# A change to a kernel

A Trainium2 kernel in Tile for eight cores. Each change is traced through the code before it is run; then its result is given, and at the end why.

## The inputs

From the reference program:

~~~python
kernel_name = 'mk_hybrid_d1_jaxref_r8_36182b'
~~~

The reference program's inputs, by name, type and shape, before any split over the cores:

~~~text
L0_attn_a_x: bfloat16 [2, 2048, 128]
L0_attn_a_Wq: bfloat16 [128, 128]
L0_attn_a_bq: bfloat16 [128]
L0_attn_a_Wk: bfloat16 [128, 128]
L0_attn_a_bk: bfloat16 [128]
L0_attn_a_Wv: bfloat16 [128, 128]
L0_attn_a_bv: bfloat16 [128]
L0_attn_a_Wo: bfloat16 [128, 128]
L0_attn_a_bo: bfloat16 [128]
L0_attn_b_W_up: bfloat16 [128, 128]
L0_attn_b_W_v: bfloat16 [128, 128]
L0_attn_b_W_proj: bfloat16 [128, 128]
L0_attn_b_identity: bfloat16 [128]
L0_attn_b_W_scan_raw: bfloat16 [128, 128]
L0_ffn_Wg: bfloat16 [128, 16]
L0_ffn_w1: bfloat16 [16, 128, 512]
L0_ffn_w2: bfloat16 [16, 512, 128]
~~~

## The kernel

This version passes the check below. Parts that the changes do not touch are left out, as marked.

~~~python
import numpy as np
import concourse.bass as bass
import concourse.tile as tile
from concourse import mybir
F32 = mybir.dt.float32
F16 = mybir.dt.float16
BF16 = mybir.dt.bfloat16
ALU = mybir.AluOpType
ACTF = mybir.ActivationFunctionType
AX = mybir.AxisListType
P = 128
CAP = 96
NE = 16
NS = NE * CAP
GROUP = [list(range(8))]
PAD = 64
BIG = 2040.0
def input_shard_spec():
    return {"L0_attn_a_x": ("core_a", None, None)}
def _polar_coeffs(l, n):
    out, u = [], 1.0
    for _ in range(n):
        if l / u >= 1 - 5e-6:
            c = ((15 / 8) / u, (-10 / 8) / u**3, (3 / 8) / u**5)
        else:
            q, r = (3 * l + u) / 4, (l + 3 * u) / 4
            for _ in range(100):
                A = np.array([[l, l**3, l**5, 1], [q, q**3, q**5, -1], [r, r**3, r**5, 1], [u, u**3, u**5, -1]])
# ... lines 29 to 32 left out
        out.append(tuple(float(v) for v in c))
        l = c[0] * l + c[1] * l**3 + c[2] * l**5
        u = 2 - l
    return out
def kernel(tc, ins, outs):
    K(tc, ins, outs).run()
class K:
    def __init__(self, tc, ins, outs):
        self.tc, self.nc, self.out = tc, tc.nc, outs[0]
        self.i = {k.replace("L0_", ""): v for k, v in ins.items()}
    def const(self, arr, name, dt, eng=None):
        nc = self.nc
        t = self.cp.tile(list(arr.shape), dt, name=name)
        np_dt = {F32: np.float32, F16: np.float16, BF16: mybir.dt.np(BF16) if hasattr(mybir.dt, "np") else None}[dt]
        if dt == BF16:
            import ml_dtypes
            np_dt = ml_dtypes.bfloat16
        d = nc.inline_tensor(np.ascontiguousarray(arr.astype(np_dt)), name="c_" + name)
        (eng or nc.sync).dma_start(out=t[:], in_=d[:])
        return t
    def core_const(self, arr, name, dt, idx):
        import ml_dtypes
        nc = self.nc
        t = self.cp.tile(list(arr.shape[1:]), dt, name=name)
        np_dt = {F32: np.float32, F16: np.float16, BF16: ml_dtypes.bfloat16}[dt]
        a2 = np.ascontiguousarray(arr.astype(np_dt).reshape(arr.shape[0], P, -1))
        d = nc.inline_tensor(a2, name="c_" + name)
        o = t[:]
        if len(t.shape) > 2:
            o = o.rearrange({3: "p a b -> p (a b)", 4: "p a b c -> p (a b c)"}[len(t.shape)])
        nc.sync.dma_start(out=o.unsqueeze(1) if False else o, in_=d[bass.ds(idx, 1), :, :].rearrange("o p f -> p (o f)"))
        return t
    def run(self):
        tc, nc = self.tc, self.nc
        pid = nc.partition_id()
        self.pid = pid
        self.j = pid % 4
        with tc.sbuf_pool(name="const", bufs=1) as self.cp, tc.sbuf_pool(name="persist", bufs=1) as self.pp:
            self.setup()
            self.attention()
            self.ffn(self.x1, "f1", self.x2)
            self.scan()
            self.ffn(self.x3, "f2", self.x4)
            self.store()
    def setup(self):
        nc, tc, i = self.nc, self.tc, self.i
        cp, pp = self.cp, self.pp
        nc.scalar.preload_act_table_set("natural_log_exp_and_others")
        xb = i["attn_a_x"]
        self.epsc = pp.tile([P, 1], F32, name="epsc")
        nc.vector.memset(self.epsc[:], 1e-5)
        self.xo = pp.tile([P, 4, P], BF16, name="xo")
        self.xall = pp.tile([P, 16, P], BF16, name="xall")
        self.wnat = pp.tile([P, 8, P], BF16, name="wnat")
        self.bqk = pp.tile([P, 2], BF16, name="bqk")
        self.bvo = pp.tile([P, 2, P], BF16, name="bvo")
        names = ["attn_a_Wq", "attn_a_Wk", "attn_a_Wv", "attn_a_Wo", "attn_b_W_up", "attn_b_W_v", "attn_b_W_proj", "attn_b_W_scan_raw"]
        eye = np.eye(P)
        xv = xb.rearrange("b (p g j) c -> p g j (b c)", g=4, j=4)
        xr = xb.rearrange("b (k p) c -> p k (b c)", p=P)
        nc.scalar.dma_start(out=self.xall[:, 0:4, :], in_=xr[:, 0:4, :])
        nc.sync.dma_start(out=self.xo[:].unsqueeze(2), in_=xv[:, :, bass.ds(self.j, 1), :])
        self.idb = self.const(eye, "idb", BF16)
        nc.scalar.dma_start(out=self.wnat[:, 0, :], in_=i[names[0]][:, :])
        nc.scalar.dma_start(out=self.wnat[:, 1, :], in_=i[names[1]][:, :])
        self.idh = self.const(eye, "idh", F16)
        nc.sync.dma_start(out=self.bqk[:, 0:1], in_=i["attn_a_bq"][:].rearrange("(p o) -> p o", o=1))
        nc.sync.dma_start(out=self.bqk[:, 1:2], in_=i["attn_a_bk"][:].rearrange("(p o) -> p o", o=1))
        hm = np.zeros((P, 4)); hm[np.arange(P), (np.arange(P) % 32) // 8] = 1
        self.hmask = self.const(hm, "hmask", F32)
        nc.scalar.dma_start(out=self.wnat[:, 2, :], in_=i[names[2]][:, :])
        kk, gg, ppn = np.arange(P)[:, None, None], np.arange(4)[None, :, None], np.arange(8)[None, None, :]
        m = np.stack([(16 * ppn + 4 * gg + jj >= kk).astype(np.float32) for jj in range(4)])
        self.mask = self.core_const(m, "mask", BF16, self.j)
        nc.sync.dma_start(out=self.bvo[:, 0, :], in_=i["attn_a_bv"][:].partition_broadcast(P))
        for q in range(1, 4):
            nc.sync.dma_start(out=self.xall[:, 4 * q:4 * q + 4, :], in_=xr[:, 4 * q:4 * q + 4, :])
        nc.sync.dma_start(out=self.wnat[:, 7, :], in_=i[names[7]][:, :])
        self.idf = self.const(eye, "idf", F32)
        E = np.zeros((P, P))
        for c in range(4):
            E[32 * c + 8, 32 * c:32 * c + 32] = 1
        self.Esum = self.const(E, "Esum", F32)
        hs = np.zeros((P, 16)); hs[np.arange(P), np.arange(P) // 8] = 1
        self.hsum = self.const(hs, "hsum", F32)
        for n in range(3, 7):
            nc.sync.dma_start(out=self.wnat[:, n, :], in_=i[names[n]][:, :])
        nc.sync.dma_start(out=self.bvo[:, 1, :], in_=i["attn_a_bo"][:].partition_broadcast(P))
        self.x1 = pp.tile([P, 4, P], F32, name="x1")
        self.x2 = pp.tile([P, 4, P], F32, name="x2")
        self.x3 = pp.tile([P, 4, P], F32, name="x3")
        self.x4 = pp.tile([P, 4, P], BF16, name="x4")
    def setup_late(self):
        nc, tc, i = self.nc, self.tc, self.i
        cp, pp = self.cp, self.pp
        self.w1 = pp.tile([P, NE, 512], BF16, name="w1")
        self.w2 = pp.tile([P, NE, 4, P], BF16, name="w2")
        for q in range(4):
            nc.gpsimd.dma_start(out=self.w1[:, 4 * q:4 * q + 4, :], in_=i["ffn_w1"][4 * q:4 * q + 4].rearrange("e c f -> c e f"))
            nc.gpsimd.dma_start(out=self.w2[:, 4 * q:4 * q + 4], in_=i["ffn_w2"][4 * q:4 * q + 4].rearrange("e (k f) d -> f e k d", f=P))
        wgb = pp.tile([P, NE], BF16, name="wgb")
        nc.sync.dma_start(out=wgb[:], in_=i["ffn_Wg"][:, :])
        self.wg = pp.tile([P, NE], F32, name="wg")
        nc.vector.tensor_copy(out=self.wg[:], in_=wgb[:])
        self.iota_s = self.const(np.broadcast_to(np.arange(NS), (P, NS)), "iota_s", F16, nc.gpsimd)
        self.iota_e = self.const(np.broadcast_to(np.arange(NE), (P, 4, NE)), "iota_e", F32)
        self.iota_k = self.const(np.arange(P)[:, None] + CAP * np.arange(NE)[None, :], "iota_k", F32)
        L = np.triu(np.ones((P, P)), 1)
        self.Lh = self.const(L, "Lh", F16)
        wA = np.zeros((8, 8, P, P)); wB = np.zeros((8, P, 8, 2))
        for c in range(8):
            for r in range(8):
# ... lines 145 to 147 left out
                wB[c, :, r, 1] = (b2 == b and j2 < j)
        eye = np.eye(P)
        self.rA = self.core_const(wA.transpose(0, 2, 1, 3), "rA", F16, self.pid)
        self.rB = self.core_const(wB, "rB", F16, self.pid)
        g = np.arange(P) // 32; d = np.arange(P) % 32
        bo = np.zeros((P, 4)); bo[np.arange(P), g] = 1
        self.bones = self.const(bo, "bones", F16)
        sl = np.zeros((64, 16, P))
        for lm in range(16):
            for gg_ in range(4):
                sl[4 * lm + gg_, lm, 32 * gg_:32 * gg_ + 32] = 1.0 / (lm // 4 + 1)
        self.slm = self.const(sl, "slm", F16)
        sel = np.zeros((P, 4, P))
        for l in range(4):
            sel[32 * l + d, l, np.arange(P)] = 1
        self.sel = self.const(sel, "sel", F16)
        self.bmask = self.const((g[:, None, None] == np.arange(4)[None, :, None]) * np.ones((1, 1, 32)), "bmask", F16)
        def shift(s):
            G, H = np.zeros((P, P)), np.zeros((P, P))
            for gg_ in range(4):
                for dd in range(32):
                    src = gg_ - s
                    if src >= 0:
                        G[32 * src + dd, 32 * gg_ + dd] = 1
                    else:
                        H[32 * (src + 4) + dd, 32 * gg_ + dd] = 1
            return G, H
        self.sh = self.const(np.stack(shift(1) + shift(2), 1), "sh", F16)
        G, H = shift(1)
        sc = np.zeros((4, P, 6, P))
        for jj in range(4):
            for k in range(1, 4):
                sc[jj, :, 2 * k - 2] = eye if jj >= k else G
                sc[jj, :, 2 * k - 1] = 0 if jj >= k else H
        self.shc = self.core_const(sc, "shc", F16, self.j)
        fx = np.ones((4, P, 1)); fx[:2, :32] = 0
        self.fix = self.core_const(fx, "fix", F32, self.j)
        idn = pp.tile([P, 4], BF16, name="idn")
        for gg_ in range(4):
            nc.gpsimd.dma_start(out=idn[32 * gg_:32 * gg_ + 32, :], in_=i["attn_b_identity"][:].rearrange("(l d) -> d l", d=32))
        self.ident = pp.tile([P, 4], F16, name="ident")
        nc.vector.tensor_copy(out=self.ident[:], in_=idn[:])
    def ln(self, pool, x, n, tag, outs):
        nc = self.nc
        st = pool.tile([P, n, 6], F32, name="st_" + tag)
        mv = pool.tile([P, n, 2], F32, name="mv_" + tag)
        rs = pool.tile([P, n], F32, name="rs_" + tag)
        for k in range(n):
            nc.vector.bn_stats(out=st[:, k, :], in_=x[:, k, :])
        for k in range(n):
            nc.vector.bn_aggr(out=mv[:, k, :], in_=st[:, k, :])
        nc.scalar.activation(rs[:], mv[:, :, 1], ACTF.Ln, bias=self.epsc[:])
        nc.scalar.activation(rs[:], rs[:], ACTF.Exp, scale=-0.5)
        for k in range(n):
            for o in outs:
                nc.vector.tensor_scalar(o[:, k, :], x[:, k, :], mv[:, k, 0:1], rs[:, k:k + 1], ALU.subtract, ALU.mult)
    def attention(self):
        nc, tc = self.nc, self.tc
        with tc.sbuf_pool(name="att", bufs=1) as ap, tc.sbuf_pool(name="attp", bufs=4) as ppool:
            self._attention(ap, ppool)
    def _attention(self, ap, ppool):
        nc, tc, pp = self.nc, self.tc, self.pp
        xno = ap.tile([P, 4, P], F16, name="xno")
        xn = ap.tile([P, 16, P], F16, name="xn")
        wT = pp.tile([P, 8, P], BF16, name="wT")
        xnT = ap.tile([P, 16, P], F16, name="xnT")
        xnoT = ap.tile([P, 4, P], F16, name="xnoT")
        kT = ap.tile([P, 2048], F16, name="kT")
        qT = ap.tile([P, 512], F16, name="qT")
        qx = ap.tile([P, 4, 512], F16, name="qx")
        va = ap.tile([P, 16, 16, 10], BF16, name="va")
        wo4 = ap.tile([P, 4, 4, 32], BF16, name="wo4")
        woT = ap.tile([P, 4, P], BF16, name="woT")
        att = ap.tile([P, 4, 512], F16, name="att")
        bqs = ap.tile([P, 2], F32, name="bqs")
        xb = ap.tile([P, 4, P], F32, name="xbo")
        self.wT = wT
        nc.gpsimd.memset(va[:, :, :, 8:9], 1.0)
        nc.gpsimd.memset(wo4[:], 0.0)
        nc.vector.tensor_copy(out=bqs[:], in_=self.bqk[:])
        with tc.psum_pool(name="psx", bufs=1) as pS, tc.psum_pool(name="psm", bufs=2) as pM, \
                tc.manual_schedule(engines={mybir.EngineType.PE}):
            po = [pS.tile([P, 512], F32, name="po%d" % b) for b in range(2)]
            for b in range(2):
                nc.vector.memset(po[b][:], 0.0)
            psv = [pS.tile([P, 2, 512], F32, name="S%d" % b) for b in range(2)]
            def wtrans(n, eng):
                ps = pM.tile([P, 512], BF16, name="ptw", tag="m")
                nc.tensor.transpose(ps[:, 0:P], self.wnat[:, n, :], self.idb[:])
                eng(out=wT[:, n, :], in_=ps[:, 0:P])
            act_copy = lambda out, in_: nc.scalar.copy(out, in_)
            wtrans(0, act_copy)
            wtrans(1, act_copy)
            self.ln(ap, self.xo, 4, "xo", [xno])
            ps = pM.tile([P, 512], F16, name="pto", tag="m")
            for g in range(4):
                nc.tensor.transpose(ps[:, g * P:(g + 1) * P], xno[:, g, :], self.idh[:])
            nc.scalar.copy(xnoT[:].rearrange("p g t -> p (g t)"), ps[:])
            pq = pM.tile([P, 512], F32, name="pq", tag="m")
            nc.tensor.matmul(pq[:], wT[:, 0, :], xnoT[:].rearrange("p g t -> p (g t)"), start=True, stop=True)
            nc.vector.tensor_scalar(qT[:], pq[:], bqs[:, 0:1], float(8 ** -0.5), ALU.add, ALU.mult)
            for s in range(4):
                nc.vector.tensor_scalar(qx[:, s, :], qT[:], self.hmask[:, s:s + 1], None, ALU.mult)
            wtrans(2, act_copy)
            def chunk_ln(q):
                self.ln(ap, self.xall[:, 4 * q:4 * q + 4, :], 4, "xa%d" % q, [xn[:, 4 * q:4 * q + 4, :]])
            def chunk_pe(q):
                ps = pM.tile([P, 512], F16, name="pta", tag="m")
                for k in range(4):
                    nc.tensor.transpose(ps[:, k * P:(k + 1) * P], xn[:, 4 * q + k, :], self.idh[:])
                if q == 0:
                    nc.scalar.copy(xnT[:, 4 * q:4 * q + 4, :].rearrange("p g t -> p (g t)"), ps[:])
                else:
                    nc.vector.tensor_copy(out=xnT[:, 4 * q:4 * q + 4, :].rearrange("p g t -> p (g t)"), in_=ps[:])
            def chunk_kv(q):
                pk = pM.tile([P, 512], F32, name="pk", tag="m")
                nc.tensor.matmul(pk[:], wT[:, 1, :], xnT[:, 4 * q:4 * q + 4, :].rearrange("p g t -> p (g t)"), start=True, stop=True)
                nc.vector.tensor_scalar(kT[:, 512 * q:512 * q + 512], pk[:], bqs[:, 1:2], None, ALU.add)
                pv = pM.tile([P, 4, P], F32, name="pv", tag="m")
                for k in range(4):
                    nc.tensor.matmul(pv[:, k, :], xnT[:, 4 * q + k, :], wT[:, 2, :], start=True, stop=True)
                nc.vector.tensor_tensor(va[:, 4 * q:4 * q + 4, :, 0:8], pv[:].rearrange("p k (h d) -> p k h d", d=8),
                                        self.bvo[:, 0, :].rearrange("p (h d) -> p h d", d=8).unsqueeze(1).to_broadcast([P, 4, 16, 8]), ALU.add)
            chunk_ln(0)
            chunk_pe(0)
            chunk_kv(0)
            chunk_ln(1)
            self.setup_late()
            steps = []
            for u in range(4):
                sp = u % 2
                for kb in range(16):
                    for ss in ([[2 * sp], [2 * sp + 1]] if kb < 8 else [[2 * sp, 2 * sp + 1]]):
                        steps.append((u, kb, ss))
            ns = len(steps)
            pts = {}
            def emit_S(i):
                u, kb, ss = steps[i]
                pr, S, n = u // 2, psv[i % 2], P - 8 * kb
                for si, s in enumerate(ss):
                    for b in range(2):
                        rg = 2 * pr + b
                        rhs = qx[32 * rg:32 * rg + 32, s, :].rearrange("p (g t) -> p g t", g=4)[:, :, 8 * kb:]
                        nc.tensor.matmul(S[:, b, 4 * n * si:4 * n * (si + 1)].rearrange("p (g t) -> p g t", g=4),
                                         kT[32 * rg:32 * rg + 32, kb * P:(kb + 1) * P], rhs, start=True, stop=True,
                                         tile_position=(32 * rg, 0))
            def emit_exp(i):
                u, kb, ss = steps[i]
                S, n, nh = psv[i % 2], P - 8 * kb, 2 * len(ss)
                pt = ppool.tile([P, 1024], BF16, name="pt", tag="pt")
                ptv = pt[:, 0:nh * 4 * n]
                nc.scalar.activation(ptv.rearrange("p (b f) -> p b f", b=2), S[:, :, 0:4 * n * len(ss)], ACTF.Exp)
                band = ptv.rearrange("p (h g t) -> p h g t", h=nh, g=4)[:, :, :, 0:8]
                nc.vector.tensor_tensor(band, band, self.mask[:].unsqueeze(1).to_broadcast([P, nh, 4, 8]), ALU.mult)
                pts[i] = ptv
            def emit_PV(i):
                u, kb, ss = steps[i]
                pr, sp, nh = u // 2, u % 2, 2 * len(ss)
                ptv = pts.pop(i)
                for si, s in enumerate(ss):
                    for b in range(2):
                        h, c = 4 * (2 * pr + b) + s, 2 * b + (s - 2 * sp)
                        nc.tensor.matmul(po[u % 2][32 * c:32 * c + 9, :].rearrange("p (g t) -> p g t", g=4)[:, :, 8 * kb:],
                                         va[:, kb, h, 0:9], ptv.rearrange("p (h g t) -> p h g t", h=nh, g=4)[:, b * len(ss) + si],
                                         start=(kb == 0), stop=(kb == 15), tile_position=(0, 32 * c), skip_group_check=True)
            def norm(u):
                raw = ppool.tile([P, 512], F32, name="raw", tag="raw", bufs=2)
                nc.vector.tensor_copy(out=raw[:], in_=po[u % 2][:])
                yield
                pb = pM.tile([P, 512], F32, name="pb", tag="m")
                nc.tensor.matmul(pb[:], self.Esum[:], raw[:], start=True, stop=True)
                rc = ppool.tile([P, 512], F32, name="rc", tag="rc", bufs=2)
                nc.vector.reciprocal(rc[:], pb[:])
                nc.vector.tensor_tensor(att[:, u, :], raw[:], rc[:], ALU.mult)
                yield
            def side():
                for q in range(1, 4):
                    chunk_pe(q)
                    yield
                    chunk_kv(q)
                    if q < 3:
                        chunk_ln(q + 1)
                    yield
                    yield
                    yield
                yield from self.polar(ap, pM)
                for u in range(4):
                    pr, sp = u // 2, u % 2
                    for c in range(4):
                        h = 4 * (2 * pr + c // 2) + 2 * sp + c % 2
                        nc.gpsimd.tensor_copy(out=wo4[:, u, c, 0:8], in_=self.wnat[:, 3, 8 * h:8 * h + 8])
                for n in (4, 5, 6):
                    wtrans(n, nc.vector.tensor_copy)
                    yield
                ps = pM.tile([P, 512], BF16, name="ptwo", tag="m")
                for u in range(4):
                    nc.tensor.transpose(ps[:, u * P:(u + 1) * P], wo4[:, u].rearrange("p c d -> p (c d)"), self.idb[:])
                nc.vector.tensor_copy(out=woT[:].rearrange("p u d -> p (u d)"), in_=ps[:])
                nc.gpsimd.tensor_tensor(xb[:], self.xo[:], self.bvo[:, 1, :].unsqueeze(1).to_broadcast([P, 4, P]), ALU.add)
                yield
            gens = [side()]
            emit_S(0)
            emit_S(1)
            for i in range(ns):
                emit_exp(i)
                if i + 2 < ns:
                    emit_S(i + 2)
                emit_PV(i)
                for gen in list(gens):
                    if next(gen, self) is self:
                        gens.remove(gen)
                u = steps[i][0]
                if i + 1 == ns or steps[i + 1][0] != u:
                    gens.append(norm(u))
            for gen in gens:
                for _ in gen:
                    pass
            px = pM.tile([P, 4, P], F32, name="px", tag="m")
            for g in range(4):
                for u in range(4):
                    nc.tensor.matmul(px[:, g, :], att[:, u, g * P:(g + 1) * P], woT[:, u, :], start=(u == 0), stop=(u == 3))
            nc.vector.tensor_tensor(self.x1[:], xb[:], px[:], ALU.add)
    def polar(self, ap, pM):
        nc = self.nc
        X = ap.tile([P, P], F32, name="pX0")
        nc.vector.tensor_copy(out=X[:], in_=self.wnat[:, 7, :])
        ones = ap.tile([P, P], F32, name="pones")
        nc.gpsimd.memset(ones[:], 1.0)
        ps = pM.tile([P, 512], F32, name="pp", tag="m")
        nc.tensor.matmul(ps[:, 0:P], X[:], X[:], start=True, stop=True)
        sq = ap.tile([P, P], F32, name="psq")
        nrm = ap.tile([P, 1], F32, name="pnrm")
        nc.scalar.activation(sq[:], ps[:, 0:P], ACTF.Square, accum_out=nrm[:])
        yield
        ps = pM.tile([P, 512], F32, name="pp", tag="m")
        nc.tensor.matmul(ps[:, 0:1], ones[:], nrm[:], start=True, stop=True)
        sc = ap.tile([P, 1], F32, name="psc")
        nc.scalar.activation(sc[:], ps[:, 0:1], ACTF.Ln)
        nc.scalar.activation(sc[:], sc[:], ACTF.Exp, scale=-0.25)
        Xs = ap.tile([P, P], F32, name="pXs")
        nc.vector.tensor_scalar(Xs[:], X[:], sc[:], None, ALU.mult)
        yield
        ps = pM.tile([P, 512], F32, name="pp", tag="m")
        nc.tensor.transpose(ps[:, 0:P], Xs[:], self.idf[:])
        XT = ap.tile([P, P], F32, name="pXT0")
        nc.vector.tensor_copy(out=XT[:], in_=ps[:, 0:P])
        yield
        X = Xs
        for it, (a, b, c) in enumerate(_polar_coeffs(1e-5, 10)):
            ps = pM.tile([P, 512], F32, name="pp", tag="m")
            nc.tensor.matmul(ps[:, 0:P], X[:], X[:], start=True, stop=True)
            A = ap.tile([P, P], F32, name="pA", tag="pA", bufs=2)
            nc.vector.tensor_copy(out=A[:], in_=ps[:, 0:P])
            aI = ap.tile([P, P], F32, name="paI", tag="paI", bufs=2)
            nc.gpsimd.tensor_scalar(aI[:], self.idf[:], a, None, ALU.mult)
            bA = ap.tile([P, P], F32, name="pbA", tag="pbA", bufs=2)
            nc.vector.scalar_tensor_tensor(bA[:], A[:], b, aI[:], ALU.mult, ALU.add)
            yield
            ps = pM.tile([P, 512], F32, name="pp", tag="m")
            nc.tensor.matmul(ps[:, 0:P], A[:], A[:], start=True, stop=True)
            B = ap.tile([P, P], F32, name="pB", tag="pB", bufs=2)
            nc.vector.scalar_tensor_tensor(B[:], ps[:, 0:P], c, bA[:], ALU.mult, ALU.add)
            yield
            ps = pM.tile([P, 512], F32, name="pp", tag="m")
            nc.tensor.matmul(ps[:, 0:P], XT[:], B[:], start=True, stop=True)
            nc.tensor.matmul(ps[:, P:2 * P], B[:], XT[:], start=True, stop=True)
            XX = ap.tile([P, 2, P], F32, name="pXX", tag="pXX", bufs=2)
            nc.vector.tensor_copy(out=XX[:].rearrange("p a b -> p (a b)"), in_=ps[:, 0:2 * P])
            X, XT = XX[:, 0, :], XX[:, 1, :]
            yield
        Wh = ap.tile([P, P], F16, name="pWh")
        nc.vector.tensor_copy(out=Wh[:], in_=X)
        self.Wb = self.pp.tile([P, 4, 4, P], F16, name="Wb")
        for l in range(4):
            ps = pM.tile([P, 512], F32, name="pp", tag="m")
            nc.tensor.matmul(ps[:, 0:P], self.sel[:, l, :], Wh[:], start=True, stop=True)
            nc.vector.tensor_tensor(self.Wb[:, l].rearrange("p m (g d) -> p m g d", g=4),
                                    ps[:, 0:P].rearrange("p (m d) -> p m d", m=4).unsqueeze(2).to_broadcast([P, 4, 4, 32]),
                                    self.bmask[:].unsqueeze(1).to_broadcast([P, 4, 4, 32]), ALU.mult)
            yield
    def ffn(self, x, tag, xo):
        nc, tc = self.nc, self.tc
        with tc.sbuf_pool(name=tag, bufs=1) as ap, tc.psum_pool(name=tag + "ps", bufs=2) as pM, tc.psum_pool(name=tag + "pg", bufs=2) as pH, tc.psum_pool(name=tag + "py", bufs=2) as pY, tc.psum_pool(name=tag + "po", bufs=1) as pO:
            xn32 = ap.tile([P, 4, P], F32, name="xn32")
            xn16 = ap.tile([P, 4, P], F16, name="xn16")
            self.ln(ap, x, 4, tag, [xn32, xn16])
            pt = pM.tile([P, 512], F32, name="pt", tag="m")
            for g in range(4):
                nc.tensor.transpose(pt[:, g * P:(g + 1) * P], xn32[:, g, :], self.idf[:])
            xT = ap.tile([P, 4, P], F32, name="xT")
            nc.vector.tensor_copy(out=xT[:].rearrange("p g t -> p (g t)"), in_=pt[:])
            pl = pM.tile([P, 4, NE], F32, name="pl", tag="m")
            for g in range(4):
                nc.tensor.matmul(pl[:, g, :], xT[:, g, :], self.wg[:], start=True, stop=True)
            t = lambda nm, dt=F32, sh=(4, NE): ap.tile([P] + list(sh), dt, name=nm)
# ... lines 443 to 472 left out
            pc = pM.tile([P, 4, NE], F32, name="pc", tag="m")
# ... lines 474 to 479 left out
            slot = t("slot", sh=(4,))
            nc.vector.scalar_tensor_tensor(slot[:], idx[:], float(CAP), lp[:], ALU.mult, ALU.add)
            over = t("over", sh=(4,))
            nc.vector.tensor_scalar(over[:], lp[:], float(CAP), 2 * BIG, ALU.is_ge, ALU.mult)
            nc.vector.tensor_tensor(slot[:], slot[:], over[:], ALU.max)
            slh = t("slh", F16, (4,))
            nc.vector.tensor_copy(out=slh[:], in_=slot[:])
            ohs = t("ohs", F16, (4, NS))
            for g in range(4):
                nc.vector.tensor_scalar(ohs[:, g, :], self.iota_s[:], slot[:, g:g + 1], None, ALU.is_equal)
            psb = pM.tile([P, 512], F32, name="psb", tag="m")
            for g in range(4):
                nc.tensor.matmul(psb[0:CAP, g * P:(g + 1) * P], slh[:, g:g + 1].to_broadcast([P, CAP]), self.idh[:], start=True, stop=True)
            slb = ap.tile([CAP, 512], F16, name="slb")
            nc.vector.tensor_copy(out=slb[:], in_=psb[0:CAP, :])
            xg = t("xg", F16, (NS,))
            for c in range(NS // 512):
                pg = pM.tile([P, 512], F32, name="pg", tag="m")
                for g in range(4):
                    nc.tensor.matmul(pg[:], xn16[:, g, :], ohs[:, g, c * 512:(c + 1) * 512], start=(g == 0), stop=(g == 3))
                nc.scalar.copy(xg[:, c * 512:(c + 1) * 512], pg[:])
            ohT = ap.tile([CAP, NE, 512], F16, name="ohT")
            y = ap.tile([CAP, NE, P], F16, name="y")
            for e in range(NE):
                nc.vector.tensor_scalar(ohT[:, e, :], slb[:], self.iota_k[0:CAP, e:e + 1], None, ALU.is_equal)
                ph = pH.tile([P, 4, CAP], F32, name="ph", tag="h")
                for k in range(4):
                    nc.tensor.matmul(ph[:, k, :], self.w1[:, e, k * P:(k + 1) * P], xg[:, e * CAP:(e + 1) * CAP], start=True, stop=True)
                h = ap.tile([P, 4, CAP], F16, name="h", tag="h", bufs=3)
                if e % 2:
                    nc.scalar.activation(h[:], ph[:], ACTF.Relu)
                else:
                    nc.vector.tensor_relu(h[:], ph[:])
                py = pY.tile([P, P], F32, name="py", tag="y")
                for k in range(4):
                    nc.tensor.matmul(py[0:CAP, :], h[:, k, :], self.w2[:, e, k, :], start=(k == 0), stop=(k == 3))
                if e % 2:
                    nc.vector.tensor_copy(out=y[:, e, :], in_=py[0:CAP, :])
                else:
                    nc.scalar.copy(y[:, e, :], py[0:CAP, :])
            wv = t("wv", F16, (8, 2 * 64))
            rv = rcv[:].rearrange("p r f -> p r f")
            nc.vector.tensor_tensor(wv[:, :, 0:64], rv[:, :, 64:128], self.rB[:, :, 0:1].to_broadcast([P, 8, 64]), ALU.mult)
            nc.vector.tensor_tensor(wv[:, :, 64:128], rv[:, :, 0:64], self.rB[:, :, 1:2].to_broadcast([P, 8, 64]), ALU.mult)
            pp_ = pM.tile([P, 4, NE], F32, name="pp_", tag="m")
            for r in range(8):
                nc.tensor.matmul(pp_[:], self.rA[:, r, :], rcv[:, r, 128:144].unsqueeze(1).to_broadcast([P, 4, NE]), start=(r == 0), stop=False)
            for r in range(8):
                for k in range(2):
                    nc.tensor.matmul(pp_[:].rearrange("p g e -> p (g e)"), self.idh[:], wv[:, r, 64 * k:64 * k + 64], start=False, stop=(r == 7 and k == 1))
            gm = t("gm")
            nc.vector.tensor_tensor(gm[:], oh, pp_[:], ALU.mult)
            gl = t("gl", sh=(4,))
            nc.vector.tensor_reduce(gl[:], gm[:], AX.X, ALU.add)
            gv = t("gv", sh=(4,))
            nc.vector.scalar_tensor_tensor(gv[:], gl[:], 256.0, gate[:], ALU.is_lt, ALU.mult)
            po = pO.tile([P, 4, P], F32, name="po")
# ... lines 537 to 540 left out
    def combine(self, sp, ps, L, R, new):
        nc = self.nc
        pV, pB, pN = ps
        t = lambda nm, dt, *sh: sp.tile([P] + list(sh), dt, name=nm, tag=nm)
# ... lines 545 to 549 left out
        psS = pV.tile([P, 512], F32, name="psS", tag="s")
        sc = psS[:, 0:64].rearrange("p (l m g) -> p l m g", l=4, m=4)
        pv = pV.tile([P, 4, P], F32, name="pv", tag="v")
# ... lines 553 to 564 left out
        G = psS[:, 64:128].rearrange("p (a m g) -> p a m g", a=4, m=4)
# ... lines 566 to 575 left out
        S = t("sS", F32, 4, 4)
        nc.vector.tensor_reduce(S[:], e[:].rearrange("p l m g -> p l g m"), AX.X, ALU.add)
        T = t("sT", F32, 4, 4, 16)
# ... lines 579 to 593 left out
        pat = pV.tile([64, 512], F16, name="pat", tag="t")
        nc.tensor.transpose(pat[:, 0:P], at[:].rearrange("p l m g -> p (l m g)"), self.idh[:])
        aT = sp.tile([64, P], F16, name="saT", tag="saT")
        nc.vector.tensor_copy(out=aT[:], in_=pat[:, 0:P])
        pn = pN.tile([P, 4, P], F32, name="pn", tag="n")
        nc.tensor.matmul(pn[:], self.idh[:], L, start=True, stop=False)
        for l in range(4):
            pb = pB.tile([P, 4, P], F32, name="pb", tag="b")
# ... lines 602 to 612 left out
    def scan(self):
        nc, tc, pp = self.nc, self.tc, self.pp
        with tc.sbuf_pool(name="scan", bufs=1) as ap, tc.sbuf_pool(name="scw", bufs=2) as sp:
            st = [ap.tile([P, 4, PAD + P], F16, name="st%d" % k) for k in range(2)]
            for s in st:
                nc.vector.tensor_copy(out=s[:, :, 0:PAD], in_=self.ident[:].unsqueeze(2).to_broadcast([P, 4, PAD]))
            q0 = ap.tile([P, 4, P], F16, name="q0")
            vb = ap.tile([P, 4, P], F16, name="vb")
            qa = ap.tile([P, 8, 4, P], F16, name="qa")
            xn = ap.tile([P, 4, P], F16, name="xns")
            xT = ap.tile([P, 4, P], F16, name="xTs")
            wpx = ap.tile([P, 4, P], F16, name="wpx")
            with tc.psum_pool(name="sc0", bufs=2) as pM:
                self.ln(ap, self.x2, 4, "sc", [xn])
                pt = pM.tile([P, 512], F16, name="pt", tag="t")
# ... lines 628 to 630 left out
                for w, dst in ((4, q0), (5, vb)):
                    pq = pM.tile([P, 4, P], F32, name="pq", tag="q")
# ... lines 633 to 641 left out
                wph = ap.tile([P, P], F16, name="wph")
                nc.vector.tensor_copy(out=wph[:], in_=self.wT[:, 6, :])
                pw = pM.tile([P, 4, P], F32, name="pw", tag="q")
# ... lines 645 to 647 left out
                aa = [None] + [ap.tile([P, 4, P], F16, name="aa%d" % k) for k in (1, 2, 3)]
                for k in (1, 2, 3):
                    src = nc.tensor.snap((self.pid // 4) * 4 + (self.pid + (4 - k)) % 4, min_val=0, max_val=7) if False else (self.pid // 4) * 4 + (self.pid + (4 - k)) % 4
                    qs = qa[:, bass.ds(src, 1), :, :].rearrange("p o l t -> p (o l) t")
                    pa = pM.tile([P, 4, P], F32, name="pa", tag="q")
# ... lines 653 to 656 left out
            with tc.psum_pool(name="scv", bufs=1) as pV, tc.psum_pool(name="scb", bufs=3) as pB, tc.psum_pool(name="scn", bufs=2) as pN:
                ps = (pV, pB, pN)
                q1 = ap.tile([P, 4, P], F16, name="q1")
                q1m = ap.tile([P, 4, P], F16, name="q1m")
                self.combine(sp, ps, aa[1][:], q0[:], q1[:])
                self.combine(sp, ps, aa[3][:], aa[2][:], q1m[:])
                fx = ap.tile([P, 4], F32, name="fx")
# ... lines 664 to 667 left out
                for s in (1, 2):
                    c = st[cur]
                    pl = pN.tile([P, 4, P], F32, name="plf", tag="n")
                    nc.tensor.matmul(pl[:], self.sh[:, 2 * s - 2, :], c[:, :, PAD:], start=True, stop=False)
                    nc.tensor.matmul(pl[:], self.sh[:, 2 * s - 1, :], c[:, :, PAD - 1:PAD + P - 1], start=False, stop=True)
                    lf = sp.tile([P, 4, P], F16, name="lf", tag="lf")
# ... lines 674 to 682 left out
            qv = ap.tile([P, 4, P], F16, name="qv")
            nc.vector.tensor_tensor(qv[:], st[cur][:, :, PAD:], vb[:], ALU.mult)
            with tc.psum_pool(name="scy", bufs=1) as pY:
                for g in range(4):
                    py = pY.tile([P, 512], F32, name="py%d" % g)
# ... lines 688 to 690 left out
    def store(self):
        nc, tc = self.nc, self.tc
        with tc.sbuf_pool(name="fin", bufs=1) as ap:
            ev = ap.tile([P, 8, 512], BF16, name="ev")
            with tc.collective(replica_groups=GROUP, shared_outs=[ev[:]], sems=1) as cc:
                (sem,) = cc.sems
                cc.remote_dma_broadcast_einops(ev[:], self.x4[:].rearrange("p g c -> p (g c)"), remote_sem=sem, repeat="R p f -> S p R f")
                cc.wait_inc(sem, 16, acquire=[ev[:]])
            ov = self.out.rearrange("b (p g j) c -> b j p g c", g=4, j=4)
            for b in range(2):
                for j in range(4):
                    (nc.sync if j % 2 else nc.scalar).dma_start(out=ov[b, j], in_=ev[:, 4 * b + j, :].rearrange("p (g c) -> p g c", g=4))
~~~

## The check

Each version is built for the chip and then run in the instruction-level simulator with its race detector on. The run must end, and the outputs must be finite and agree with the reference within bounds. A version can fail by a data race, a semaphore race, a deadlock, NaN or inf, wrong values, a read of memory that it has not written, or a refusal by the build. The simulator fills memory that was never written with NaN and refuses most reads of bytes that still belong to an earlier tile. Tile gives a tile its slot at its first write; tiles of one tag take their slots in the order in which the code first writes them, while other ready work may be reordered; a deadlock over slots is found when the kernel is built. The race detector takes semaphore waits and drains, with what follows from them, as order. Queue order serves between TensorE's matmuls and transposes, except in the row-tile case below; on another engine it does not order a compute instruction's write after an earlier compute instruction's read, whatever the distance. It also counts as data races, when nothing orders them, two engines on one PSUM bank and 32-partition quadrant, reads included; two matmuls from different row tiles of one tiling mode into one bank and quadrant; and two Pool instructions in which different Q7 cores both read or both write the same 16 partitions, the cores being counted from each operand's start partition. A wait on an engine's compute instruction covers its earlier compute instructions. Most reads of SBUF or PSUM bytes last written under another tensor's name are refused, padding included.

## Change 1, to the kernel above

~~~diff
--- before.py
+++ after.py
@@ -68,8 +68,9 @@
         self.pid = pid
         self.j = pid % 4
         with tc.sbuf_pool(name="const", bufs=1) as self.cp, tc.sbuf_pool(name="persist", bufs=1) as self.pp:
-            self.setup()
-            self.attention()
+            with tc.manual_schedule(engines={mybir.EngineType.SP, mybir.EngineType.PE}):
+                self.setup()
+                self.attention()
             self.ffn(self.x1, "f1", self.x2)
             self.scan()
             self.ffn(self.x3, "f2", self.x4)
@@ -77,7 +78,6 @@
     def setup(self):
         nc, tc, i = self.nc, self.tc, self.i
         cp, pp = self.cp, self.pp
-        nc.scalar.preload_act_table_set("natural_log_exp_and_others")
         xb = i["attn_a_x"]
         self.epsc = pp.tile([P, 1], F32, name="epsc")
         nc.vector.memset(self.epsc[:], 1e-5)
@@ -90,21 +90,23 @@
         eye = np.eye(P)
         xv = xb.rearrange("b (p g j) c -> p g j (b c)", g=4, j=4)
         xr = xb.rearrange("b (k p) c -> p k (b c)", p=P)
-        nc.scalar.dma_start(out=self.xall[:, 0:4, :], in_=xr[:, 0:4, :])
+        self.idb = self.const(eye, "idb", BF16, nc.scalar)
+        nc.scalar.dma_start(out=self.wnat[:, 0, :], in_=i[names[0]][:, :])
         nc.sync.dma_start(out=self.xo[:].unsqueeze(2), in_=xv[:, :, bass.ds(self.j, 1), :])
-        self.idb = self.const(eye, "idb", BF16)
-        nc.scalar.dma_start(out=self.wnat[:, 0, :], in_=i[names[0]][:, :])
+        nc.scalar.dma_start(out=self.xall[:, 0:1, :], in_=xr[:, 0:1, :])
+        self.idh = self.const(eye, "idh", F16)
         nc.scalar.dma_start(out=self.wnat[:, 1, :], in_=i[names[1]][:, :])
-        self.idh = self.const(eye, "idh", F16)
+        nc.scalar.preload_act_table_set("natural_log_exp_and_others")
         nc.sync.dma_start(out=self.bqk[:, 0:1], in_=i["attn_a_bq"][:].rearrange("(p o) -> p o", o=1))
         nc.sync.dma_start(out=self.bqk[:, 1:2], in_=i["attn_a_bk"][:].rearrange("(p o) -> p o", o=1))
         hm = np.zeros((P, 4)); hm[np.arange(P), (np.arange(P) % 32) // 8] = 1
         self.hmask = self.const(hm, "hmask", F32)
-        nc.scalar.dma_start(out=self.wnat[:, 2, :], in_=i[names[2]][:, :])
+        nc.sync.dma_start(out=self.wnat[:, 2, :], in_=i[names[2]][:, :])
+        nc.sync.dma_start(out=self.xall[:, 1:4, :], in_=xr[:, 1:4, :])
+        nc.sync.dma_start(out=self.bvo[:, 0, :], in_=i["attn_a_bv"][:].partition_broadcast(P))
         kk, gg, ppn = np.arange(P)[:, None, None], np.arange(4)[None, :, None], np.arange(8)[None, None, :]
         m = np.stack([(16 * ppn + 4 * gg + jj >= kk).astype(np.float32) for jj in range(4)])
         self.mask = self.core_const(m, "mask", BF16, self.j)
-        nc.sync.dma_start(out=self.bvo[:, 0, :], in_=i["attn_a_bv"][:].partition_broadcast(P))
         for q in range(1, 4):
             nc.sync.dma_start(out=self.xall[:, 4 * q:4 * q + 4, :], in_=xr[:, 4 * q:4 * q + 4, :])
         nc.sync.dma_start(out=self.wnat[:, 7, :], in_=i[names[7]][:, :])
@@ -125,16 +127,10 @@
     def setup_late(self):
         nc, tc, i = self.nc, self.tc, self.i
         cp, pp = self.cp, self.pp
-        self.w1 = pp.tile([P, NE, 512], BF16, name="w1")
-        self.w2 = pp.tile([P, NE, 4, P], BF16, name="w2")
-        for q in range(4):
-            nc.gpsimd.dma_start(out=self.w1[:, 4 * q:4 * q + 4, :], in_=i["ffn_w1"][4 * q:4 * q + 4].rearrange("e c f -> c e f"))
-            nc.gpsimd.dma_start(out=self.w2[:, 4 * q:4 * q + 4], in_=i["ffn_w2"][4 * q:4 * q + 4].rearrange("e (k f) d -> f e k d", f=P))
-        wgb = pp.tile([P, NE], BF16, name="wgb")
+        wgb = self.wgb = pp.tile([P, NE], BF16, name="wgb")
         nc.sync.dma_start(out=wgb[:], in_=i["ffn_Wg"][:, :])
         self.wg = pp.tile([P, NE], F32, name="wg")
-        nc.vector.tensor_copy(out=self.wg[:], in_=wgb[:])
-        self.iota_s = self.const(np.broadcast_to(np.arange(NS), (P, NS)), "iota_s", F16, nc.gpsimd)
+        self.iota_s = self.const(np.broadcast_to(np.arange(NS), (P, NS)), "iota_s", F16)
         self.iota_e = self.const(np.broadcast_to(np.arange(NE), (P, 4, NE)), "iota_e", F32)
         self.iota_k = self.const(np.arange(P)[:, None] + CAP * np.arange(NE)[None, :], "iota_k", F32)
         L = np.triu(np.ones((P, P)), 1)
@@ -182,11 +178,19 @@
         self.shc = self.core_const(sc, "shc", F16, self.j)
         fx = np.ones((4, P, 1)); fx[:2, :32] = 0
         self.fix = self.core_const(fx, "fix", F32, self.j)
-        idn = pp.tile([P, 4], BF16, name="idn")
+        idn = self.idn = pp.tile([P, 4], BF16, name="idn")
         for gg_ in range(4):
-            nc.gpsimd.dma_start(out=idn[32 * gg_:32 * gg_ + 32, :], in_=i["attn_b_identity"][:].rearrange("(l d) -> d l", d=32))
+            nc.sync.dma_start(out=idn[32 * gg_:32 * gg_ + 32, :], in_=i["attn_b_identity"][:].rearrange("(l d) -> d l", d=32))
         self.ident = pp.tile([P, 4], F16, name="ident")
-        nc.vector.tensor_copy(out=self.ident[:], in_=idn[:])
+        self.w1 = pp.tile([P, NE, 512], BF16, name="w1")
+        self.w2 = pp.tile([P, NE, 4, P], BF16, name="w2")
+        for q in range(4):
+            nc.sync.dma_start(out=self.w1[:, 4 * q:4 * q + 4, :], in_=i["ffn_w1"][4 * q:4 * q + 4].rearrange("e c f -> c e f"))
+            nc.sync.dma_start(out=self.w2[:, 4 * q:4 * q + 4], in_=i["ffn_w2"][4 * q:4 * q + 4].rearrange("e (f k) d -> f e k d", k=4))
+    def late_casts(self):
+        nc = self.nc
+        nc.vector.tensor_copy(out=self.wg[:], in_=self.wgb[:])
+        nc.vector.tensor_copy(out=self.ident[:], in_=self.idn[:])
     def ln(self, pool, x, n, tag, outs):
         nc = self.nc
         st = pool.tile([P, n, 6], F32, name="st_" + tag)
@@ -225,8 +229,7 @@
         nc.gpsimd.memset(va[:, :, :, 8:9], 1.0)
         nc.gpsimd.memset(wo4[:], 0.0)
         nc.vector.tensor_copy(out=bqs[:], in_=self.bqk[:])
-        with tc.psum_pool(name="psx", bufs=1) as pS, tc.psum_pool(name="psm", bufs=2) as pM, \
-                tc.manual_schedule(engines={mybir.EngineType.PE}):
+        with tc.psum_pool(name="psx", bufs=1) as pS, tc.psum_pool(name="psm", bufs=2) as pM:
             po = [pS.tile([P, 512], F32, name="po%d" % b) for b in range(2)]
             for b in range(2):
                 nc.vector.memset(po[b][:], 0.0)
@@ -243,42 +246,50 @@
             for g in range(4):
                 nc.tensor.transpose(ps[:, g * P:(g + 1) * P], xno[:, g, :], self.idh[:])
             nc.scalar.copy(xnoT[:].rearrange("p g t -> p (g t)"), ps[:])
+            nc.vector.tensor_scalar(bqs[:, 0:1], self.bqk[:, 0:1], float(8 ** -0.5), None, ALU.mult)
+            nc.vector.tensor_copy(out=bqs[:, 1:2], in_=self.bqk[:, 1:2])
             pq = pM.tile([P, 512], F32, name="pq", tag="m")
             nc.tensor.matmul(pq[:], wT[:, 0, :], xnoT[:].rearrange("p g t -> p (g t)"), start=True, stop=True)
-            nc.vector.tensor_scalar(qT[:], pq[:], bqs[:, 0:1], float(8 ** -0.5), ALU.add, ALU.mult)
+            nc.scalar.activation(qT[:], pq[:], ACTF.Identity, bias=bqs[:, 0:1], scale=float(8 ** -0.5))
+            wtrans(2, act_copy)
+            def chunk_ln(k0, k1):
+                self.ln(ap, self.xall[:, k0:k1, :], k1 - k0, "xa%d" % k0, [xn[:, k0:k1, :]])
+            def chunk_pe(k0, k1):
+                ps = pM.tile([P, 512], F16, name="pta", tag="m")
+                for k in range(k0, k1):
+                    nc.tensor.transpose(ps[:, (k - k0) * P:(k - k0 + 1) * P], xn[:, k, :], self.idh[:])
+                o, i_ = xnT[:, k0:k1, :].rearrange("p g t -> p (g t)"), ps[:, 0:(k1 - k0) * P]
+                if k0 == 0:
+                    nc.scalar.copy(o, i_)
+                else:
+                    nc.vector.tensor_copy(out=o, in_=i_)
+            def chunk_kv(k0, k1):
+                n = k1 - k0
+                pk = pM.tile([P, 512], F32, name="pk", tag="m")
+                nc.tensor.matmul(pk[:, 0:n * P], wT[:, 1, :], xnT[:, k0:k1, :].rearrange("p g t -> p (g t)"), start=True, stop=True)
+                if k0 == 0:
+                    nc.scalar.activation(kT[:, k0 * P:k1 * P], pk[:, 0:n * P], ACTF.Identity, bias=bqs[:, 1:2])
+                else:
+                    nc.vector.tensor_scalar(kT[:, k0 * P:k1 * P], pk[:, 0:n * P], bqs[:, 1:2], None, ALU.add)
+                pv = pM.tile([P, 4, P], F32, name="pv", tag="m")
+                for k in range(n):
+                    nc.tensor.matmul(pv[:, k, :], xnT[:, k0 + k, :], wT[:, 2, :], start=True, stop=True)
+                nc.vector.tensor_tensor(va[:, k0:k1, :, 0:8], pv[:, 0:n].rearrange("p k (h d) -> p k h d", d=8),
+                                        self.bvo[:, 0, :].rearrange("p (h d) -> p h d", d=8).unsqueeze(1).to_broadcast([P, n, 16, 8]), ALU.add)
+            chunk_ln(0, 1)
+            chunk_pe(0, 1)
             for s in range(4):
                 nc.vector.tensor_scalar(qx[:, s, :], qT[:], self.hmask[:, s:s + 1], None, ALU.mult)
-            wtrans(2, act_copy)
-            def chunk_ln(q):
-                self.ln(ap, self.xall[:, 4 * q:4 * q + 4, :], 4, "xa%d" % q, [xn[:, 4 * q:4 * q + 4, :]])
-            def chunk_pe(q):
-                ps = pM.tile([P, 512], F16, name="pta", tag="m")
-                for k in range(4):
-                    nc.tensor.transpose(ps[:, k * P:(k + 1) * P], xn[:, 4 * q + k, :], self.idh[:])
-                if q == 0:
-                    nc.scalar.copy(xnT[:, 4 * q:4 * q + 4, :].rearrange("p g t -> p (g t)"), ps[:])
-                else:
-                    nc.vector.tensor_copy(out=xnT[:, 4 * q:4 * q + 4, :].rearrange("p g t -> p (g t)"), in_=ps[:])
-            def chunk_kv(q):
-                pk = pM.tile([P, 512], F32, name="pk", tag="m")
-                nc.tensor.matmul(pk[:], wT[:, 1, :], xnT[:, 4 * q:4 * q + 4, :].rearrange("p g t -> p (g t)"), start=True, stop=True)
-                nc.vector.tensor_scalar(kT[:, 512 * q:512 * q + 512], pk[:], bqs[:, 1:2], None, ALU.add)
-                pv = pM.tile([P, 4, P], F32, name="pv", tag="m")
-                for k in range(4):
-                    nc.tensor.matmul(pv[:, k, :], xnT[:, 4 * q + k, :], wT[:, 2, :], start=True, stop=True)
-                nc.vector.tensor_tensor(va[:, 4 * q:4 * q + 4, :, 0:8], pv[:].rearrange("p k (h d) -> p k h d", d=8),
-                                        self.bvo[:, 0, :].rearrange("p (h d) -> p h d", d=8).unsqueeze(1).to_broadcast([P, 4, 16, 8]), ALU.add)
-            chunk_ln(0)
-            chunk_pe(0)
-            chunk_kv(0)
-            chunk_ln(1)
+            chunk_kv(0, 1)
+            chunk_ln(1, 4)
             self.setup_late()
             steps = []
-            for u in range(4):
-                sp = u % 2
+            for us in ((0, 1), (2,), (3,)):
                 for kb in range(16):
-                    for ss in ([[2 * sp], [2 * sp + 1]] if kb < 8 else [[2 * sp, 2 * sp + 1]]):
-                        steps.append((u, kb, ss))
+                    for u in us:
+                        sp = u % 2
+                        for ss in ([[2 * sp], [2 * sp + 1]] if kb < 8 else [[2 * sp, 2 * sp + 1]]):
+                            steps.append((u, kb, ss))
             ns = len(steps)
             pts = {}
             def emit_S(i):
@@ -321,15 +332,15 @@
                 nc.vector.tensor_tensor(att[:, u, :], raw[:], rc[:], ALU.mult)
                 yield
             def side():
-                for q in range(1, 4):
-                    chunk_pe(q)
-                    yield
-                    chunk_kv(q)
+                cks = ((1, 4), (4, 8), (8, 12), (12, 16))
+                for q, ck in enumerate(cks):
+                    chunk_pe(*ck)
+                    yield (0.5 if q == 0 else 1.0)
+                    chunk_kv(*ck)
                     if q < 3:
-                        chunk_ln(q + 1)
-                    yield
-                    yield
-                    yield
+                        chunk_ln(*cks[q + 1])
+                    yield (2.0 if q == 0 else 5.0)
+                self.late_casts()
                 yield from self.polar(ap, pM)
                 for u in range(4):
                     pr, sp = u // 2, u % 2
@@ -345,7 +356,7 @@
                 nc.vector.tensor_copy(out=woT[:].rearrange("p u d -> p (u d)"), in_=ps[:])
                 nc.gpsimd.tensor_tensor(xb[:], self.xo[:], self.bvo[:, 1, :].unsqueeze(1).to_broadcast([P, 4, P]), ALU.add)
                 yield
-            gens = [side()]
+            gens, now = [[0.0, side()]], 0.0
             emit_S(0)
             emit_S(1)
             for i in range(ns):
@@ -353,14 +364,19 @@
                 if i + 2 < ns:
                     emit_S(i + 2)
                 emit_PV(i)
+                u, kb, ss = steps[i]
+                now += 0.05 + len(ss) * 8 * (P - 8 * kb) * 0.00084
                 for gen in list(gens):
-                    if next(gen, self) is self:
-                        gens.remove(gen)
-                u = steps[i][0]
-                if i + 1 == ns or steps[i + 1][0] != u:
-                    gens.append(norm(u))
+                    if gen[0] <= now:
+                        d = next(gen[1], self)
+                        if d is self:
+                            gens.remove(gen)
+                        else:
+                            gen[0] = now + (d or 2.0)
+                if kb == 15:
+                    gens.append([now, norm(u)])
             for gen in gens:
-                for _ in gen:
+                for _ in gen[1]:
                     pass
             px = pM.tile([P, 4, P], F32, name="px", tag="m")
             for g in range(4):
@@ -504,7 +520,7 @@
                 nc.vector.tensor_scalar(ohT[:, e, :], slb[:], self.iota_k[0:CAP, e:e + 1], None, ALU.is_equal)
                 ph = pH.tile([P, 4, CAP], F32, name="ph", tag="h")
                 for k in range(4):
-                    nc.tensor.matmul(ph[:, k, :], self.w1[:, e, k * P:(k + 1) * P], xg[:, e * CAP:(e + 1) * CAP], start=True, stop=True)
+                    nc.tensor.matmul(ph[:, k, :], self.w1[:, e, k:512:4], xg[:, e * CAP:(e + 1) * CAP], start=True, stop=True)
                 h = ap.tile([P, 4, CAP], F16, name="h", tag="h", bufs=3)
                 if e % 2:
                     nc.scalar.activation(h[:], ph[:], ACTF.Relu)
~~~

### Trace

1. The diff, hunk by hunk.
 - run: `manual_schedule` over SP and PE now wraps `setup` and `attention`.
 - setup: the table preload moves down; `idb` loads on the scalar queue; `xall` block 0 is on scalar and blocks 1 to 3 on sync; `wnat` 2 moves to sync and `bvo` 0 moves ahead of `mask`.
 - setup_late: `w1`, `w2`, `iota_s`, `idn` move from gpsimd to sync; `w2` rows regroup as "(f k)"; the casts move to `late_casts`.
 - _attention: the inner manual schedule goes; `bqs` is rescaled; `qT` and the first `kT` come from ACT Identity; chunks become (0,1), (1,4), (4,8), (8,12), (12,16).
 - steps: u=0 and u=1 interleave.
 - side/gens: time-gated, ending with the loop and the drain.
 - ffn: `w1` is read as `k:512:4`.

2. Can SP in program order block? The SP DMAs printed inside the manual schedule are all loads into `const` and `persist` tiles with bufs=1 and distinct names, so none waits for a slot or for compute. `w1` and `w2` are last, and no load waits on a consumer. Descriptors: `w1` has 4 runs of 1 KiB per partition. `idn` has 128 elements per DMA. Both are far below the 65,535 per engine that the Trainium skill's DMA page gives for HWDGE. No cast or accumulate occurs: bf16 to bf16, and the inline tensors have the tile's dtype. No cycle here.

3. Are all bytes of `xall` and `wnat` loaded? `xall` 0:1, 1:4, then 4q for q=1..3 gives 16 blocks. `wnat` receives 0, 1, 2, 7 and 3 to 6. `idb` is written before the first `wtrans`. Complete.

4. Is the q scaling the same? Before: (pq + b)·s. Now `bqs[:, 0:1]` = b·s, and the activation gives pq·s + b·s. The earlier `tensor_copy(out=bqs[:], ...)` stays, then both columns are overwritten before any reader; these are tracked writes on DVE. The Trainium skill's ScalarE page gives func(scale·in + bias) and lists identity as filler in every table set. For `kT`, column 1 is the plain bias. Values agree.

5. The first chunk. `chunk_pe(0,1)` writes `ps[:, 0:128]` and the copy reads exactly that. `chunk_kv(0,1)` writes `pk[:, 0:128]` and `pv[:, 0]`, reading the same. `ln` with n=1 makes [P,1,6], [P,1,2], [P,1]; names `xa0`, `xa1`, `xa4`, `xa8`, `xa12` are distinct. Extra space is three tiny tiles. No unwritten read.

6. Is every `kT` and `va` block written in program order before its reader? `emit_S(i+2)` is issued in trip i. Step cost is 0.05 + len·8·n·0.00084.
 - Trip 0: now = 0.910; side (due 0.0) emits `chunk_pe(1,4)`, next due 1.41.
 - Trip 1: now = 1.820; `chunk_kv(1,4)` and `chunk_ln(4,8)`, next due 3.82.
 - Trip 2 issues S(4), the first kb=1 step. Written one trip earlier: tight but closed.
 - Trip 4: now = 4.497, `chunk_pe(4,8)`, due 5.497. Trip 6: now = 6.209, `chunk_kv(4,8)`, due 11.209. The first kb=4 step is 16, issued in trip 14.
 - Trip 13: about 11.77, `chunk_pe(8,12)`. Trip 15: about 13.27, `chunk_kv(8,12)`, due 18.27. kb=8 begins at step 32, issued in trip 30.
 - Trip 23: about 18.62, `chunk_pe(12,16)`. Trip 25: about 19.79, `chunk_kv(12,16)`. kb=12 begins at step 40, issued in trip 38.
 Each `chunk_ln` precedes its `chunk_pe`: (1,4) before the loop, the others from `cks[q + 1]`. Every PV follows its S, so `va` is covered too.

7. Do interleaved accumulations collide? u=0 uses `po[0]`, u=1 uses `po[1]`, separate tiles and banks. Inside a bank, c = 2b + (s − 2sp) gives four quadrants, and `start` at kb=0 clears only its own quadrant, as the Trainium skill's PSUM page states for trn2. Then u=2 writes `po[0]` with start. Steps 0 to 47 belong to u=0, 1; step 46 is u=0 kb=15 and appends norm(0) after the gens loop. Trip 47 runs norm(0)'s first piece, copying `po[0]` to `raw`, and appends norm(1). Trip 48 issues PV(48), u=2, after that copy in program order; norm(1) then copies `po[1]`, which u=3 first writes in trip 72. norm(2) copies `po[0]` in trip 72 or later, with nobody overwriting it. Each kb=15 is one step per u, so four norms arise.

8. Row tiles in S: rg = 2pr + b writes bank b of `psv[i % 2]`. S(i+2) on the same pair is emitted after exp(i), which reads both banks, so a wait through ACT separates rows 0/1 from rows 2/3 when u=2 starts. Within a step the two row tiles have different banks. No collision.

9. Slots of tag `m` (two) with PE in program order: every piece between yields writes its PSUM tile and emits its readers before yielding (`chunk_pe`, `chunk_kv`, each `polar` piece, `wtrans`, norm's `pb`). No tile is held over a yield that needs later PE work. `raw` and `rc` have bufs=2: norm(0) and norm(1) finish about 2.0 after their first pieces, long before norm(2) near trip 72. No cycle.

10. Does side finish? The total of now is about 63, and polar's 37 yields at 2.0 overrun it. The final drain iterates `gen[1]` for each, side first, then the norms, all before `px`. `late_casts` runs at the first resume after 24.79, so `wg` and `ident` are written before `ffn` and `scan`. `d or 2.0` handles None, and a returned `self` removes the pair.

11. FFN permutation. `h[:, k]` partition f is hidden unit 4f + k, since k:512:4 gives 128 columns for k=0 (0..508) and k=3 (3..511). `w2` with "(f k)", k=4, holds row 4f + k at [f, e, k]. The contraction sums the same 512 products. A stationary step of 4 elements lies in the range that the TensorE page allows for fast weight load. Both ffn calls use this code. Relu is elementwise, so order is immaterial.

12. Partly left out: combine, ffn, scan, setup_late and _polar_coeffs; a reader of `w1` or `w2` there cannot be seen.

13. Weighing: no step leads to a fault. The riskiest new access is S(4) reading `kT` block 1; `yield (0.5 if q == 0 else 1.0)` closes it, putting `chunk_kv(1,4)` in trip 1. The residue is builder treatment of the wider manual schedule and of the stepped slice. The forecast is a pass.

Verdict before the run: it passes the check (chance of passing: 85 in 100).

### Result

The version passed the check.

## Why change 1 passed

A near version read memory that it had not written, or went out of bounds:

~~~text
concourse.bass_interp.WorkerFailure: Worker process crashed during simulation: 1 (exit code 1), 2 (exit code 1), 3 (exit code 1), 4 (exit code 1), 5 (exit code 1), 6 (exit code 1), 7 (exit code 1), 8 (exit code 1)
Worker 1 raised RuntimeError: Attempt to read data for sbuf tensor kT_164 (id: 28) accessed memory that's uninitialized
(The other workers' errors are in this exception's `raised`, and on stderr.)
~~~

From that version to this one:

~~~diff
--- before.py
+++ after.py
@@ -336,5 +336,5 @@
                 for q, ck in enumerate(cks):
                     chunk_pe(*ck)
-                    yield 1.0
+                    yield (0.5 if q == 0 else 1.0)
                     chunk_kv(*ck)
                     if q < 3:
~~~

The easiest place to break is the first `kb=1` score step. The interleaved `steps` loop gives four steps at `kb=0` (0 to 3), so `emit_S(4)` reads `kT[32 * rg:32 * rg + 32, kb * P:(kb + 1) * P]` in block 1. It is issued in trip 2, ahead of that trip's generator calls. Block 1 is written by `chunk_kv(1, 4)`, so that call must come by trip 1.

Each of the first trips adds 0.05 + 8·128·0.00084 = 0.910 to `now`. Trip 0 emits `chunk_pe(1, 4)` at 0.910. With `yield (0.5 if q == 0 else 1.0)` it is due at 1.410, so trip 1, at 1.820, emits `chunk_kv(1, 4)`. The near version's `yield 1.0` makes it due at 1.910, missed at 1.820 and met only in trip 2 at 2.730, after `emit_S(4)`.

The message, "sbuf tensor kT_164 ... uninitialized", names that tensor. It does not name the instruction, but with `yield 1.0` a recount of the trips leaves `emit_S(4)` as the only score step issued ahead of the write of its block. What decides it is the order in which the code emits them: a read traced before its write has no earlier write to wait for. Later chunks have wide slack: `chunk_kv(4, 8)` comes in trip 6 against trip 14.

The trace in hindsight. The forecast was right. Step 6 decided it: trips 1 and 2, 0.910, 1.820, the due time 1.410 and the later trips 6, 15 and 25 all recount. Step 7 closes the other real risk, `po[0]` being copied by `norm(0)` in trip 47 before step 48 writes it. The result settles, for the check, the doubt in step 13 about the wider manual schedule and the stepped slice, and step 12's reservation about left-out lines; it settles nothing about the chip.

To carry over. When producer pieces are paced by an estimated clock instead of one per trip, compute the trip in which each piece is emitted and compare it with the trip that issues its first reader, lookahead included, starting with the first block.
